# Raw Bass kernel for layernorm, causal attention and RWKV channel mix, pipelined over batches with a three-bank PSUM ring and hand-placed semaphores

A Trainium2 kernel in raw Bass, reviewed for correctness before it was run.

## The reference

~~~python
import numpy as np
import jax
import jax.numpy as jnp
def _softmax(x, axis=-1):
    return jax.nn.softmax(x, axis=axis)
def _gelu(x):
    return jax.nn.gelu(x, approximate=True)
def _silu(x):
    return jax.nn.silu(x)
def _sigmoid(x):
    return jax.nn.sigmoid(x)
def _layernorm(x, axis=-1, eps=1e-05):
    m = jnp.mean(x, axis=axis, keepdims=True)
    v = jnp.var(x, axis=axis, keepdims=True)
    return (x - m) / jnp.sqrt(v + eps)
def _scatter_add(tgt, idx, src, axis=0):
    return tgt.at[idx].add(src)
def _segment_sum(src, seg, n):
    return jax.ops.segment_sum(src, seg, n)
kernel_name = 'mk_prb_d1_jaxref_r4_fd8524'
def setup_inputs(seed: int=0):
    np.random.seed(seed)
    _w = jnp.asarray
    def _L0_attn_setup():
        import jax, jax.numpy as jnp
        import numpy as np
        D_MODEL = 256
        NUM_HEADS = 16
        BATCH = 2
        SEQ = 512
        def _trunc_normal(key, shape, std):
            return jax.random.truncated_normal(key, -3.0, 3.0, shape, dtype=jnp.float32) * std
        key = jax.random.key(seed)
        kx, kq, kk, kv, ko = jax.random.split(key, 5)
        std = (2.0 / (D_MODEL + D_MODEL)) ** 0.5
        return {'X': jax.random.normal(kx, (BATCH, SEQ, D_MODEL), dtype=jnp.float32), 'q_proj': _trunc_normal(kq, (D_MODEL, D_MODEL), std), 'k_proj': _trunc_normal(kk, (D_MODEL, D_MODEL), std), 'v_proj': _trunc_normal(kv, (D_MODEL, D_MODEL), std), 'o_proj': _trunc_normal(ko, (D_MODEL, D_MODEL), std)}
    _L0_attn_in = _L0_attn_setup()
    def _L0_ffn_setup():
        import jax, jax.numpy as jnp
        import numpy as np
        DIM = 256
        def _reference_tuple_inner(x, W_r, W_k, W_v, mu_r, mu_k):
            B, T, C = x.shape
            x_prev = jnp.concatenate([jnp.zeros((B, 1, C), x.dtype), x[:, :-1, :]], axis=1)
            xr = mu_r * x + (1.0 - mu_r) * x_prev
            xk = mu_k * x + (1.0 - mu_k) * x_prev
            r = jax.nn.sigmoid(jnp.einsum('btc,dc->btd', xr, W_r))
            k = jnp.einsum('btc,dc->btd', xk, W_k)
            k_act = jnp.square(jax.nn.relu(k))
            out = r * jnp.einsum('btc,dc->btd', k_act, W_v)
            new_state = x[:, -1, :]
            return (out, new_state)
        key = jax.random.key(seed)
        ks = jax.random.split(key, 6)
        B, T, C = (8, 512, DIM)
        x = jax.random.normal(ks[0], (B, T, C), dtype=jnp.float32)
        s = 1.0 / np.sqrt(C)
        W_r = jax.random.uniform(ks[1], (C, C), jnp.float32, -s, s)
        W_k = jax.random.uniform(ks[2], (C, C), jnp.float32, -s, s)
        W_v = jax.random.uniform(ks[3], (C, C), jnp.float32, -s, s)
        mu_r = jax.random.uniform(ks[4], (C,), jnp.float32)
        mu_k = jax.random.uniform(ks[5], (C,), jnp.float32)
        return {'x': x, 'W_r': W_r, 'W_k': W_k, 'W_v': W_v, 'mu_r': mu_r, 'mu_k': mu_k}
    _L0_ffn_in = _L0_ffn_setup()
    _d = {'L0_attn_X': _L0_attn_in['X'], 'L0_attn_q_proj': _L0_attn_in['q_proj'], 'L0_attn_k_proj': _L0_attn_in['k_proj'], 'L0_attn_v_proj': _L0_attn_in['v_proj'], 'L0_attn_o_proj': _L0_attn_in['o_proj'], 'L0_ffn_W_r': _L0_ffn_in['W_r'], 'L0_ffn_W_k': _L0_ffn_in['W_k'], 'L0_ffn_W_v': _L0_ffn_in['W_v'], 'L0_ffn_mu_r': _L0_ffn_in['mu_r'], 'L0_ffn_mu_k': _L0_ffn_in['mu_k']}
    _x0 = _d['L0_attn_X']
    _d['L0_attn_X'] = jax.random.normal(jax.random.fold_in(jax.random.key(seed), 1), (32, 512, 256), dtype=_x0.dtype)
    del _x0
    return _d
def reference(L0_attn_X, L0_attn_q_proj, L0_attn_k_proj, L0_attn_v_proj, L0_attn_o_proj, L0_ffn_W_r, L0_ffn_W_k, L0_ffn_W_v, L0_ffn_mu_r, L0_ffn_mu_k):
    def _L0_attn_ref(X, q_proj, k_proj, v_proj, o_proj):
        import jax, jax.numpy as jnp
        import numpy as np
        D_MODEL = 256
        NUM_HEADS = 16
        BATCH = 2
        SEQ = 512
        def _trunc_normal(key, shape, std):
            return jax.random.truncated_normal(key, -3.0, 3.0, shape, dtype=jnp.float32) * std
        B, S, D = X.shape
        H = NUM_HEADS
        d_k = D // H
        q_w = q_proj.reshape(H, d_k, D)
        k_w = k_proj.reshape(H, d_k, D)
        v_w = v_proj.reshape(H, d_k, D)
        o_w = o_proj.reshape(D, H, d_k).transpose(1, 0, 2)
        q = jnp.einsum('hkd,bsd->bhsk', q_w, X)
        k = jnp.einsum('hkd,bsd->bhsk', k_w, X)
        v = jnp.einsum('hkd,bsd->bhsk', v_w, X)
        scale = 1.0 / jnp.sqrt(jnp.asarray(d_k, dtype=X.dtype))
        scores = jnp.einsum('bhqk,bhsk->bhqs', q, k) * scale
        causal = jnp.tril(jnp.ones((S, S), dtype=bool))
        scores = jnp.where(causal, scores, jnp.asarray(-jnp.inf, dtype=scores.dtype))
        attn = jax.nn.softmax(scores, axis=-1)
        attn_out = jnp.einsum('bhqs,bhsk->bhqk', attn, v)
        return jnp.einsum('hdv,bhsv->bsd', o_w, attn_out)
    def _L0_ffn_ref(x, W_r, W_k, W_v, mu_r, mu_k):
        import jax, jax.numpy as jnp
        import numpy as np
        DIM = 256
        def _reference_tuple_inner(x, W_r, W_k, W_v, mu_r, mu_k):
            B, T, C = x.shape
            x_prev = jnp.concatenate([jnp.zeros((B, 1, C), x.dtype), x[:, :-1, :]], axis=1)
            xr = mu_r * x + (1.0 - mu_r) * x_prev
            xk = mu_k * x + (1.0 - mu_k) * x_prev
            r = jax.nn.sigmoid(jnp.einsum('btc,dc->btd', xr, W_r))
            k = jnp.einsum('btc,dc->btd', xk, W_k)
            k_act = jnp.square(jax.nn.relu(k))
            out = r * jnp.einsum('btc,dc->btd', k_act, W_v)
            new_state = x[:, -1, :]
            return (out, new_state)
        return _reference_tuple_inner(x, W_r, W_k, W_v, mu_r, mu_k)[0]
    x = L0_attn_X
    xn = _layernorm(x, axis=-1)
    x = x + _L0_attn_ref(xn, L0_attn_q_proj, L0_attn_k_proj, L0_attn_v_proj, L0_attn_o_proj) + _L0_ffn_ref(xn, L0_ffn_W_r, L0_ffn_W_k, L0_ffn_W_v, L0_ffn_mu_r, L0_ffn_mu_k)
    return x
_drawn_inputs = setup_inputs
def setup_inputs(seed=0):
    import zlib
    import numpy as np
    out = dict(_drawn_inputs(seed))
    spreads = {}
    factors = {'L0_ffn_W_r': 3.214, 'L0_ffn_mu_r': 6.459}
    for name, (base, spread) in spreads.items():
        noise = np.random.default_rng([zlib.crc32(name.encode()), seed]).standard_normal(out[name].shape)
        drawn = base * np.exp(spread * noise) if base else spread * noise
        out[name] = jnp.asarray(drawn.astype(out[name].dtype))
    for name, factor in factors.items():
        out[name] = (out[name] * factor).astype(out[name].dtype)
    return out
~~~

## The kernel

A first version; none has passed the check yet.

The kernel computes x + attention(layernorm(x)) + channel_mix(layernorm(x)) for 32 batches, with all five engines running the same schedule of slots and ordering themselves through semaphores. Projections use a high and low float32r split of both operands. Softmax shifts come from a first pass of masked row maxima, which is placed in a spare contraction row of the stacked queries. The maxima of one batch overlap the scores, exponentials and value products of the batch before it. Three rotating PSUM banks, counted by `filled` and `drained`, serve all the other products.

~~~python
import concourse.bass as bass
from concourse import mybir
from contextlib import ExitStack
def attention_and_channel_mix(
    nc: bass.Bass,
    x: bass.AP,
    wq_t: bass.AP,
    wk_t: bass.AP,
    wv_t: bass.AP,
    wo_t: bass.AP,
    fr_t: bass.AP,
    fk_t: bass.AP,
    fv_t: bass.AP,
    mu: bass.AP,
    out: bass.AP,
):
    f32 = mybir.dt.float32
    f32r = mybir.dt.float32r
    bf16 = mybir.dt.bfloat16
    ALU = mybir.AluOpType
    ACT = mybir.ActivationFunctionType
    AX = mybir.AxisListType.X
    BATCH, SEQ, D = x.shape
    P = 128
    HEADS = 16
    DH = D // HEADS
    TILES = SEQ // P
    CH = D // P
    PAIRS = HEADS // 2
    GROUPS = 4
    HALF = P // 2
    SHIFT_ROW = 3 * DH
    VW = DH + 1
    SCALE = float(DH) ** -0.5
    EPS = 1e-5
    MASKED = -1.0e38
    UNITS = []
    for g in range(GROUPS):
        heads4 = [(pair, par) for pair in (2 * g, 2 * g + 1) for par in range(2)]
        UNITS += [(0, pair, par) for pair, par in heads4]
        UNITS += [(1, pair, par) for pair, par in heads4]
        UNITS += [(2, pair, None) for pair in (2 * g, 2 * g + 1)]
    NU = len(UNITS)
    GU = NU // GROUPS
    LOTS = [(g * GU + a, g * GU + z) for g in range(GROUPS) for a, z in ((0, 4), (4, 8), (8, 10))]
    NL = len(LOTS)
    LAG = 2
    NPB = 8
    NSB = 3
    lot_of = [n for n, (a, z) in enumerate(LOTS) for _ in range(a, z)]
    NR = 3
    A_SLOTS = NU + 1
    P_LIST = ["xT0", "xT1", "q0", "q1", "k0", "k1", "v0", "v1", "kf0", "kf1", "r0", "r1", "wv0", "wv1"]
    F_LIST = ["ot0", "ot1", "ot2", "ot3", "oc0", "oc1", "op0", "op1"]
    C_LIST = ["xT0", "xT1", "q0", "q1", "k0", "k1", "v0", "v1", "ot0", "ot1", "ot2", "ot3",
              "kf0", "kf1", "oc0", "oc1", "r0", "r1", "op0", "op1", "wv0", "wv1"]
    TURN = A_SLOTS + len(C_LIST)
    PRO = 2 * len(P_LIST) + A_SLOTS
    assert TURN % NR == 0 and PRO % NR == 0
    class Stage:
        def __init__(self, first, b, names):
            self.first, self.b, self.names = first, b, names
        def slot(self, name):
            g = self.first + (name if isinstance(name, int) else self.names.index(name))
            return g % NR, self.b * (TURN // NR) + g // NR
    def wait(eng, sem, value):
        if not (isinstance(value, int) and value <= 0):
            eng.wait_ge(sem, value)
    ctx = ExitStack()
    with ctx:
        def sb(name, shape, dt):
            return ctx.enter_context(nc.sbuf_tensor(name, shape, dt))
        def sem(name):
            return ctx.enter_context(nc.semaphore(name))
        q_stack = [sb(f"q_stack{p}", [P, 2, PAIRS, SEQ], f32r) for p in range(2)]
        k_stack = [sb(f"k_stack{p}", [P, PAIRS, SEQ], f32r) for p in range(2)]
        v_ones = [sb(f"v_ones{p}", [P, TILES, HEADS, VW], f32) for p in range(2)]
        probs = sb("probs", [P, NPB, SEQ], f32)
        relu_k = probs[:, 0:2, :]
        gate = probs[:, 2:4, :]
        o_cols = sb("o_cols", [P, GROUPS, SEQ], f32)
        split_a = sb("split_a", [P, 2, CH, SEQ], f32r)
        split_b = sb("split_b", [P, 2, CH, SEQ], f32r)
        xs = sb("xs", [P, 2, CH, SEQ + 2], f32r)
        x_in = sb("x_in", [P, TILES, D], f32)
        rows = sb("rows", [P, TILES, D], f32)
        acc = [sb(f"acc{p}", [P, TILES, D], f32) for p in range(2)]
        weight = {n: sb(f"w_{n}", [P, 2, CH, D], f32r)
                  for n in ("q", "k", "v", "o", "ra", "rb", "ka", "kb", "fv")}
        ident = sb("ident", [P, P], f32)
        ident_h = sb("ident_h", [P, P], bf16)
        mask_h = sb("mask_h", [P, P], bf16)
        maxes = sb("maxes", [P, 2, PAIRS, TILES], f32)
        shifts = sb("shifts", [2 * PAIRS * TILES, P], f32)
        zeros = sb("zeros", [PAIRS * TILES, P], f32)
        ones = sb("ones", [PAIRS * TILES, P], f32)
        mus = sb("mus", [P, 2, CH], f32)
        one_minus_mus = sb("one_minus_mus", [P, 2, CH], f32)
        stats = sb("stats", [P, TILES, 6], f32)
        mean_var = sb("mean_var", [P, TILES, 2], f32)
        neg_mean = sb("neg_mean", [P, TILES], f32)
        var_eps = sb("var_eps", [P, TILES], f32)
        rstd = sb("rstd", [P, TILES], f32)
        minus_half = sb("minus_half", [P, TILES], f32)
        inv_den = sb("inv_den", [P, TILES, HEADS], f32)
        bank = [ctx.enter_context(nc.psum_tensor(f"bank{n}", [P, SEQ], f32)) for n in range(NR)]
        score = [ctx.enter_context(nc.psum_tensor(f"score{n}", [P, SEQ], f32)) for n in range(NSB)]
        attn = [ctx.enter_context(nc.psum_tensor(f"attn{n}", [P, SEQ], f32)) for n in range(2)]
        weights_in, mus_in, ones_in = sem("weights_in"), sem("mus_in"), sem("ones_in")
        cleared, consts_ready, setup_step = sem("cleared"), sem("consts_ready"), sem("setup_step")
        x_loaded, x_used = sem("x_loaded"), sem("x_used")
        bn_ready, moments_ready, ln_scalars, rstd_ready, rows_ready = (
            sem("bn_ready"), sem("moments_ready"), sem("ln_scalars"), sem("rstd_ready"), sem("rows_ready"))
        filled = [sem(f"filled{n}") for n in range(NR)]
        drained = [sem(f"drained{n}") for n in range(NR)]
        x_hi, qk_hi, o_hi = sem("x_hi"), sem("qk_hi"), sem("o_hi")
        relu_ready, act_hi, squared, act_split = sem("relu_ready"), sem("act_hi"), sem("squared"), sem("act_split")
        gate_ready, mixed, acc_ready = sem("gate_ready"), sem("mixed"), sem("acc_ready")
        inv_ready = sem("inv_ready")
        q_stacked, k_stacked, shift_in, stored = sem("q_stacked"), sem("k_stacked"), sem("shift_in"), sem("stored")
        score_filled, exp_done, masked, lot_done, o_copied = (
            sem("score_filled"), sem("exp_done"), sem("masked"), sem("lot_done"), sem("o_copied"))
        QD, KD = 16 * (2 * CH * 0 + 6 + 2), 16 * 6
        def schedule(do_ab, do_c):
            do_c(Stage(0, 0, P_LIST), None, 0, 0)
            do_ab(Stage(len(P_LIST), 0, None), None, 0, 1)
            do_c(Stage(len(P_LIST) + A_SLOTS, 0, P_LIST), None, 1, 1)
            def turn(b, parity):
                do_ab(Stage(PRO, b, None), b, b + 1, parity)
                do_c(Stage(PRO + A_SLOTS, b, C_LIST), b, b + 2, parity)
            turn(0, 0)
            turn(1, 1)
            return turn
        def epilogue(do_ab, do_c):
            last = BATCH - 2
            end = PRO + TURN * last
            do_ab(Stage(end, 0, None), last, last + 1, 0)
            do_c(Stage(end + A_SLOTS, 0, F_LIST), last, None, 0)
            do_ab(None, last + 1, None, 1)
            do_c(Stage(end + A_SLOTS + len(F_LIST), 0, F_LIST), last + 1, None, 1)
        def run(eng, do_ab, do_c):
            turn = schedule(do_ab, do_c)
            with eng.Fori(1, (BATCH - 2) // 2) as i:
                turn(i * 2, 0)
                turn(i * 2 + 1, 1)
            epilogue(do_ab, do_c)
        block = ctx.enter_context(nc.Block())
        @block.sync
        def _(sp):
            for n, w in enumerate((wq_t, wk_t, wv_t, wo_t, fr_t, fk_t, fv_t)):
                sp.dma_start(probs[:, n, :], w).then_inc(weights_in, 16)
            sp.dma_start(mus[:, :, :], mu).then_inc(mus_in, 16)
            def load_x(b):
                sp.dma_start(x_in[:, :, :], x[bass.ds(b, 1), :, :].rearrange("b (t p) d -> p (b t) d", p=P)
                             ).then_inc(x_loaded, 16)
            load_x(0)
            sp.wait_ge(cleared, 3)
            for p in range(2):
                for par in range(2):
                    r = HALF * par + SHIFT_ROW
                    sp.dma_start(k_stack[p][r:r + 1, :, :].bitcast(f32), ones[:, :]).then_inc(ones_in, 16)
            def do_ab(st, b, c, parity):
                if c is None:
                    return
                bank_n, uses = st.slot(NU)
                sp.wait_ge(drained[bank_n], uses + 1)
                for par in range(2):
                    r, rows_n = HALF * par + SHIFT_ROW, PAIRS * TILES
                    sp.dma_start(q_stack[1 - parity][r:r + 1, par, :, :].bitcast(f32),
                                 shifts[par * rows_n:(par + 1) * rows_n, :]).then_inc(shift_in, 16)
            def do_c(st, b, c, parity):
                if c is not None:
                    qs, ks = q_stack[parity], k_stack[parity]
                    if b is not None:
                        sp.wait_ge(score_filled, NU * (b + 1))
                        sp.wait_ge(shift_in, 32 * (b + 1))
                    for par in range(2):
                        r = HALF * par + SHIFT_ROW
                        sp.dma_start(qs[r:r + 1, par, :, :].bitcast(f32), zeros[:, :]).then_inc(q_stacked, 16)
                    for names, src, terms, done in ((("q0", "q1"), split_a, (0, 0, 1), q_stacked),
                                                    (("k0", "k1"), split_b, (0, 1, 0), k_stacked)):
                        for name in names:
                            bank_n, uses = st.slot(name)
                            sp.wait_ge(drained[bank_n], uses + 1)
                        for par in range(2):
                            for n, part in enumerate(terms):
                                r = HALF * par + DH * n
                                dst = (qs[r:r + DH, par, :, :] if src is split_a else ks[r:r + DH, :, :])
                                sp.dma_start(dst.bitcast(f32),
                                             src[HALF * par:HALF * (par + 1), part, :, :].bitcast(f32)
                                             ).then_inc(done, 16)
                if b is not None:
                    bank_n, uses = st.slot("op1")
                    sp.wait_ge(drained[bank_n], uses + 1)
                    sp.dma_start(out[bass.ds(b, 1), :, :].rearrange("b (t p) d -> p (b t) d", p=P),
                                 acc[parity][:, :, :]).then_inc(stored, 16)
                if c is not None and not (isinstance(c, int) and c == BATCH - 1):
                    sp.wait_ge(x_used, 2 * (c + 1))
                    load_x(c + 1)
            def turn_end(turn):
                turn(BATCH - 4, 0)
                turn(BATCH - 3, 1)
            turn = schedule(do_ab, do_c)
            with sp.Fori(1, (BATCH - 2) // 2 - 1) as i:
                turn(i * 2, 0)
                turn(i * 2 + 1, 1)
            turn_end(turn)
            epilogue(do_ab, do_c)
            sp.wait_ge(stored, 16 * BATCH)
        @block.gpsimd
        def _(pool):
            nc.gpsimd.memset(zeros[:, :], 0.0).then_inc(cleared, 1)
            nc.gpsimd.memset(ones[:, :], 1.0).then_inc(cleared, 1)
            nc.gpsimd.memset(minus_half[:, :], -0.5).then_inc(consts_ready, 1)
            nc.gpsimd.memset(ident[:, :], 1.0).then_inc(consts_ready, 1)
            nc.gpsimd.memset(ident_h[:, :], 1.0).then_inc(consts_ready, 1)
            nc.gpsimd.memset(mask_h[:, :], 0.0).then_inc(consts_ready, 1)
            pool.wait_ge(consts_ready, 4)
            for m in (ident, ident_h):
                nc.gpsimd.affine_select(out=m[:, :], in_=m[:, :], compare_op=ALU.is_equal, fill=0.0, base=0,
                                        pattern=[[-1, P]], channel_multiplier=1).then_inc(consts_ready, 1)
            nc.gpsimd.affine_select(out=mask_h[:, :], in_=mask_h[:, :], compare_op=ALU.is_ge, fill=MASKED, base=0,
                                    pattern=[[-1, P]], channel_multiplier=1).then_inc(consts_ready, 1)
            def layernorm(c, last_read):
                wait(pool, ln_scalars, 2 * (c + 1))
                nc.gpsimd.tensor_tensor(rstd[:, :], var_eps[:, :], minus_half[:, :], ALU.pow).then_inc(rstd_ready, 1)
                wait(pool, rstd_ready, c + 1)
                if last_read is not None:
                    pool.wait_ge(filled[last_read[0]], last_read[1] + 1)
                for t in range(TILES):
                    nc.gpsimd.tensor_scalar(rows[:, t, :], x_in[:, t, :], neg_mean[:, t:t + 1], rstd[:, t:t + 1],
                                            ALU.add, ALU.mult).then_inc(rows_ready, 1)
            def do_ab(st, b, c, parity):
                for n, (kind, _, _) in enumerate(UNITS):
                    if b is not None:
                        pool.wait_ge(exp_done, NU * b + n + 1)
                        tile = probs[:, n % NPB, :]
                        if kind == 0:
                            view, pattern = tile[:, 0:P], [[1, P]]
                        else:
                            apart = SEQ - P if kind == 1 else SEQ // 2
                            view = tile.rearrange("p (a k) -> p a k", k=P)[:, 0::apart // P, :]
                            pattern = [[0, 2], [1, P]]
                        nc.gpsimd.affine_select(out=view, in_=view, compare_op=ALU.is_ge, fill=0.0, base=0,
                                                pattern=pattern, channel_multiplier=-1).then_inc(masked, 1)
                    if n == NU // 2 and b is not None and c is not None and not (isinstance(c, int) and c == BATCH - 1):
                        if isinstance(b, int) and b == 0:
                            last = Stage(len(P_LIST) + A_SLOTS, 0, P_LIST).slot("xT1")
                        else:
                            last = Stage(PRO + A_SLOTS - TURN, b, C_LIST).slot("oc1")
                        layernorm(c + 1, last)
                if b is None:
                    layernorm(1, Stage(0, 0, P_LIST).slot("xT1"))
            def do_c(st, b, c, parity):
                if c is None:
                    return
                for m in range(CH):
                    wait(pool, act_hi, CH * c + m + 1)
                    nc.gpsimd.tensor_tensor(relu_k[:, m, :], relu_k[:, m, :], relu_k[:, m, :], ALU.mult
                                            ).then_inc(squared, 1)
                for m in range(2):
                    wait(pool, mixed, 2 * c + m + 1)
                    if b is not None:
                        pool.wait_ge(stored, 16 * (b + 1))
                    nc.gpsimd.tensor_tensor(
                        acc[parity][:, 2 * m:2 * m + 2, :], gate[:, m, :].rearrange("p (t d) -> p t d", t=2),
                        x_in[:, 2 * m:2 * m + 2, :], ALU.add).then_inc(x_used, 1)
            layernorm(0, None)
            run(pool, do_ab, do_c)
        @block.scalar
        def _(act):
            def do_ab(st, b, c, parity):
                for n, (kind, pair, par) in enumerate(UNITS):
                    if b is None:
                        continue
                    act.wait_ge(score_filled, NU * b + n + 1)
                    wait(act, lot_done, NL * b + (lot_of[n - NPB] + 1 if n >= NPB else lot_of[NU + n - NPB] + 1 - NL))
                    nc.scalar.activation(probs[:, n % NPB, :], score[n % NSB][:, :], ACT.Exp).then_inc(exp_done, 1)
                    if n >= GU and n % GU == 5:
                        copy_out(b, n // GU - 1)
                if b is not None:
                    copy_out(b, GROUPS - 1)
                if c is not None:
                    bank_n, uses = st.slot(NU)
                    act.wait_ge(filled[bank_n], uses + 1)
                    wait(act, shift_in, 32 * c)
                    nc.scalar.mul(shifts[:, :], bank[bank_n][0:2 * PAIRS * TILES, 0:P], -1.0
                                  ).then_inc(drained[bank_n], 1)
            def copy_out(b, g):
                act.wait_ge(lot_done, NL * b + 3 * (g + 1))
                nc.scalar.copy(o_cols[:, g, :], attn[g % 2][:, :]).then_inc(o_copied, 1)
            def do_c(st, b, c, parity):
                for name in st.names:
                    kind, m = name[:-1], int(name[-1])
                    if kind in ("ot", "op", "wv"):
                        continue
                    bank_n, uses = st.slot(name)
                    act.wait_ge(filled[bank_n], uses + 1)
                    src = bank[bank_n][:, :]
                    if kind == "xT":
                        nc.scalar.copy(xs[:, 0, m, 2:SEQ + 2], src).then_inc(x_hi, 1)
                    if kind == "q":
                        if m == 0 and c is not None:
                            pass
                        nc.scalar.mul(split_a[:, 0, m, :], src, SCALE).then_inc(qk_hi, 1)
                    if kind == "k":
                        nc.scalar.copy(split_b[:, 0, m, :], src).then_inc(qk_hi, 1)
                    if kind == "v":
                        nc.scalar.copy(v_ones[parity][:, 2 * m:2 * m + 2, :, 0:DH],
                                       src.rearrange("p (t h d) -> p t h d", t=2, h=HEADS)
                                       ).then_inc(drained[bank_n], 1)
                    if kind == "kf":
                        nc.scalar.activation(relu_k[:, m, :], src, ACT.Relu).then_inc(drained[bank_n], 1)
                        act.wait_ge(drained[bank_n], uses + 1)
                        wait(act, k_stacked, KD * (c + 1))
                        nc.scalar.activation(split_b[:, 0, m, :], relu_k[:, m, :], ACT.Square).then_inc(act_hi, 1)
                    if kind == "oc":
                        if c is not None:
                            wait(act, q_stacked, QD * (c + 1))
                        nc.scalar.copy(split_a[:, 0, m, :], src).then_inc(o_hi, 1)
                    if kind == "r":
                        nc.scalar.activation(gate[:, m, :], src, ACT.Tanh, scale=0.5).then_inc(gate_ready, 1)
                        act.wait_ge(gate_ready, 1) if False else None
            run(act, do_ab, do_c)
        @block.vector
        def _(dve):
            steps = [0]
            def step(ins):
                steps[0] += 1
                ins.then_inc(setup_step, 1)
                dve.wait_ge(setup_step, steps[0])
            for p in range(2):
                step(nc.vector.memset(q_stack[p][:, :, :, :].bitcast(f32), 0.0))
                step(nc.vector.memset(k_stack[p][:, :, :].bitcast(f32), 0.0))
                step(nc.vector.memset(v_ones[p][:, :, :, :], 1.0))
                step(nc.vector.memset(attn[p][:, :], 0.0))
            nc.vector.memset(xs[:, :, :, 0:2].bitcast(f32), 0.0).then_inc(cleared, 1)
            dve.wait_ge(weights_in, 16 * 7)
            dve.wait_ge(mus_in, 16)
            step(nc.vector.tensor_scalar(one_minus_mus[:, :, :], mus[:, :, :], -1.0, 1.0, ALU.mult, ALU.add))
            step(nc.vector.tensor_scalar(probs[:, 6, :], probs[:, 6, :], 0.5, None, ALU.mult))
            def split(name, src):
                hi, lo = (weight[name][:, n, :, :] for n in range(2))
                src = src.rearrange("p (c d) -> p c d", c=CH)
                step(nc.vector.tensor_copy(hi, src))
                step(nc.vector.tensor_tensor(lo, src, hi.bitcast(f32), ALU.subtract))
            for n, name in enumerate(("q", "k", "v", "o")):
                split(name, probs[:, n, :])
            split("fv", probs[:, 6, :])
            for n, name in enumerate("rk"):
                for half, factor in (("a", mus), ("b", one_minus_mus)):
                    for c in range(CH):
                        step(nc.vector.tensor_scalar(probs[:, 7, c * D:(c + 1) * D], probs[:, 4 + n, c * D:(c + 1) * D],
                                                     factor[:, n, c:c + 1], None, ALU.mult))
                    split(name + half, probs[:, 7, :])
            def layernorm(c):
                dve.wait_ge(x_loaded, 16 * (c + 1))
                for t in range(TILES):
                    nc.vector.bn_stats(stats[:, t, :], x_in[:, t, :]).then_inc(bn_ready, 1)
                dve.wait_ge(bn_ready, TILES * (c + 1))
                for t in range(TILES):
                    nc.vector.bn_aggr(mean_var[:, t, :], stats[:, t, :]).then_inc(moments_ready, 1)
                dve.wait_ge(moments_ready, TILES * (c + 1))
                wait(dve, rows_ready, TILES * c)
                nc.vector.tensor_scalar(neg_mean[:, :], mean_var[:, :, 0], -1.0, None, ALU.mult).then_inc(ln_scalars, 1)
                nc.vector.tensor_scalar(var_eps[:, :], mean_var[:, :, 1], EPS, None, ALU.add).then_inc(ln_scalars, 1)
            def do_ab(st, b, c, parity):
                if c is not None:
                    for n, (kind, pair, par) in enumerate(UNITS):
                        bank_n, uses = st.slot(n)
                        dve.wait_ge(filled[bank_n], uses + 1)
                        src = bank[bank_n]
                        if kind == 0:
                            ins = nc.vector.tensor_reduce(maxes[:, par, pair, 3:4], src[:, :], AX, ALU.max)
                        if kind == 1:
                            nc.vector.tensor_reduce(maxes[:, par, pair, 2:3], src[:, 0:SEQ - P], AX, ALU.max)
                            ins = nc.vector.tensor_reduce(maxes[:, par, pair, 0:1], src[:, SEQ - P:SEQ], AX, ALU.max)
                        if kind == 2:
                            ins = nc.vector.tensor_reduce(maxes[:, :, pair, 1], src[:, :].rearrange("p (a k) -> p a k", a=2),
                                                          AX, ALU.max)
                        ins.then_inc(drained[bank_n], 1)
                        if n == NU // 4 and b is not None and not (isinstance(c, int) and c == BATCH - 1):
                            layernorm(c + 1)
                if b is None:
                    layernorm(1)
            def do_c(st, b, c, parity):
                for name in st.names:
                    kind, m = name[:-1], int(name[-1])
                    bank_n, uses = st.slot(name)
                    src = bank[bank_n][:, :]
                    if kind == "xT":
                        dve.wait_ge(x_hi, CH * c + m + 1)
                        nc.vector.tensor_tensor(xs[:, 1, m, 2:SEQ + 2], src, xs[:, 0, m, 2:SEQ + 2].bitcast(f32),
                                                ALU.subtract).then_inc(drained[bank_n], 1)
                    if kind == "q":
                        dve.wait_ge(qk_hi, 2 * CH * c + m + 1)
                        nc.vector.scalar_tensor_tensor(split_a[:, 1, m, :], src, SCALE, split_a[:, 0, m, :].bitcast(f32),
                                                       ALU.mult, ALU.subtract).then_inc(drained[bank_n], 1)
                    if kind == "k":
                        dve.wait_ge(qk_hi, 2 * CH * c + CH + m + 1)
                        nc.vector.tensor_tensor(split_b[:, 1, m, :], src, split_b[:, 0, m, :].bitcast(f32),
                                                ALU.subtract).then_inc(drained[bank_n], 1)
                    if kind == "ot":
                        dve.wait_ge(filled[bank_n], uses + 1)
                        per_head = src.rearrange("p (h d) -> p h d", h=HEADS)
                        nc.vector.reciprocal(inv_den[:, m, :], per_head[:, :, DH]).then_inc(inv_ready, 1)
                        dve.wait_ge(inv_ready, TILES * b + m + 1)
                        nc.vector.tensor_tensor(rows[:, m, :].rearrange("p (h d) -> p h d", h=HEADS), per_head[:, :, 0:DH],
                                                inv_den[:, m, :].unsqueeze(2).to_broadcast([P, HEADS, DH]), ALU.mult
                                                ).then_inc(drained[bank_n], 1)
                    if kind == "kf":
                        dve.wait_ge(squared, CH * c + m + 1)
                        nc.vector.tensor_tensor(split_b[:, 1, m, :], relu_k[:, m, :], split_b[:, 0, m, :].bitcast(f32),
                                                ALU.subtract).then_inc(act_split, 1)
                    if kind == "oc":
                        dve.wait_ge(o_hi, CH * b + m + 1)
                        nc.vector.tensor_tensor(split_a[:, 1, m, :], src, split_a[:, 0, m, :].bitcast(f32),
                                                ALU.subtract).then_inc(drained[bank_n], 1)
                    if kind == "op":
                        dve.wait_ge(filled[bank_n], uses + 1)
                        dve.wait_ge(x_used, 2 * (b + 1))
                        nc.vector.tensor_tensor(acc[parity][:, 2 * m:2 * m + 2, :], src.rearrange("p (t d) -> p t d", t=2),
                                                acc[parity][:, 2 * m:2 * m + 2, :], ALU.add).then_inc(drained[bank_n], 1)
                    if kind == "wv":
                        dve.wait_ge(filled[bank_n], uses + 1)
                        dve.wait_ge(gate_ready, 2 * c + m + 1)
                        nc.vector.scalar_tensor_tensor(gate[:, m, :], gate[:, m, :], 1.0, src, ALU.add, ALU.mult
                                                       ).then_inc(mixed, 1)
            layernorm(0)
            run(dve, do_ab, do_c)
        @block.tensor
        def _(pe):
            pe.wait_ge(consts_ready, 7)
            pe.wait_ge(cleared, 3)
            pe.wait_ge(ones_in, 16 * 4)
            pe.wait_ge(setup_step, 1)
            def open_slot(st, name):
                bank_n, uses = st.slot(name)
                if name == "kf0" or not (isinstance(uses, int) and uses == 0):
                    wait(pe, drained[bank_n], uses)
                return bank_n, bank[bank_n]
            def maxima(st, c, n, parity):
                kind, pair, par = UNITS[n]
                qs, ks = q_stack[parity], k_stack[parity]
                bank_n, dst = open_slot(st, n)
                if kind == 0:
                    parts = [(0, SEQ, par, 3)]
                    masks = dst[:, SEQ - P:SEQ], mask_h[:, :]
                if kind == 1:
                    parts = [(0, SEQ - P, par, 2), (SEQ - P, P, par, 0)]
                    masks = dst[:, SEQ // 2:SEQ], mask_h[:, :].unsqueeze(1).to_broadcast([P, 2, P])
                if kind == 2:
                    parts = [(0, SEQ // 2, 0, 1), (SEQ // 2, SEQ // 2, 1, 1)]
                    masks = (dst[:, :].rearrange("p (a k) -> p a k", k=P)[:, 1::2, :],
                             mask_h[:, :].unsqueeze(1).to_broadcast([P, 2, P]))
                for i, (at, keys, pr, tile) in enumerate(parts):
                    nc.tensor.matmul(dst[:, at:at + keys], qs[:, pr, pair, tile * P:(tile + 1) * P], ks[:, pair, 0:keys],
                                     start=(i == 0), stop=False, skip_group_check=True)
                nc.tensor.matmul(masks[0], ident_h[:, :], masks[1], start=False, stop=True, skip_group_check=True
                                 ).then_inc(filled[bank_n], 1)
            def scores(b, n, parity):
                kind, pair, par = UNITS[n]
                qs, ks = q_stack[parity], k_stack[parity]
                dst = score[n % NSB]
                before = n - NSB if n >= NSB else NU - 1 - (NU - 1 - n) % NSB - NU
                wait(pe, exp_done, NU * b + before + 1)
                if kind == 0:
                    parts = [(0, par, 0)]
                if kind == 1:
                    parts = [(0, par, 1), (SEQ - P, par, 3)]
                if kind == 2:
                    parts = [(0, 0, 2), (SEQ // 2, 1, 2)]
                for at, pr, tile in parts:
                    queries = SEQ - tile * P
                    ins = nc.tensor.matmul(dst[:, at:at + queries], ks[:, pair, tile * P:(tile + 1) * P],
                                           qs[:, pr, pair, tile * P:SEQ], start=True, stop=True)
                ins.then_inc(score_filled, 1)
            def lot(b, n, parity):
                first, end = LOTS[n]
                g = n // 3
                if n % 3 == 0:
                    wait(pe, o_copied, GROUPS * b + g - 1)
                pe.wait_ge(masked, NU * b + end)
                todo = []
                for u in range(first, end):
                    kind, pair, par = UNITS[u]
                    if kind == 0:
                        todo += [(0, u, pair, par, 0, 0)]
                    if kind == 1:
                        todo += [(0, u, pair, par, 0, 1), (1, u, pair, par, SEQ - P, 3)]
                    if kind == 2:
                        todo += [(0, u, pair, 0, 0, 2), (0, u, pair, 1, SEQ // 2, 2)]
                todo.sort(key=lambda x: x[0])
                for _, u, pair, par, at, tile in todo:
                    quad = (pair % 2) * 2 + par
                    head = 4 * g + quad
                    queries = SEQ - tile * P
                    ins = nc.tensor.matmul(attn[g % 2][32 * quad:32 * quad + VW, tile * P:SEQ],
                                           v_ones[parity][:, tile, head, :], probs[:, u % NPB, at:at + queries],
                                           start=(tile == 0), stop=(tile == 2), skip_group_check=True)
                ins.then_inc(lot_done, 1)
            def do_ab(st, b, c, parity):
                if c is not None:
                    pe.wait_ge(q_stacked, QD * (c + 1))
                    pe.wait_ge(k_stacked, KD * (c + 1))
                if b is not None:
                    pe.wait_ge(shift_in, 32 * (b + 1))
                todo = list(range(NL))
                for n in range(NU):
                    if c is not None:
                        maxima(st, c, n, 1 - parity)
                    if b is not None:
                        scores(b, n, parity)
                        if todo and LOTS[todo[0]][1] - 1 + LAG <= n:
                            lot(b, todo.pop(0), parity)
                if c is not None:
                    bank_n, dst = open_slot(st, NU)
                    last, uses = st.slot(NU - 1)
                    pe.wait_ge(drained[last], uses + 1)
                    nc.tensor.transpose(dst[0:2 * PAIRS * TILES, 0:P], maxes[:, :, :, :].rearrange("p a b c -> p (a b c)"),
                                        ident[:, :]).then_inc(filled[bank_n], 1)
                if b is not None:
                    for n in todo:
                        lot(b, n, parity)
            def three(dst, a, w, terms, flip):
                n, last = 0, len(terms) * CH - 1
                for ah, wh in ((0, 0), (0, 1), (1, 0)):
                    pass
            def products(dst, pairs):
                for n, (lhs, rhs) in enumerate(pairs):
                    ins = nc.tensor.matmul(dst, lhs, rhs, start=(n == 0), stop=(n == len(pairs) - 1))
                return ins
            SPLIT = ((0, 0), (0, 1), (1, 0))
            def columns(dst, m, sources):
                return products(dst[:, :], [(w[:, pw, c, m * P:(m + 1) * P], a(pa, c))
                                            for pa, pw in SPLIT for a, w in sources for c in range(CH)])
            def tokens(dst, m, sources):
                for i in range(2):
                    cut = slice((2 * m + i) * P, (2 * m + i + 1) * P)
                    ins = products(dst[:, i * D:(i + 1) * D], [(a(pa, c)[:, cut], w[:, pw, c, :])
                                                              for pa, pw in SPLIT for a, w in sources for c in range(CH)])
                return ins
            def now(part, c):
                return xs[:, part, c, 2:SEQ + 2]
            def before(part, c):
                return xs[:, part, c, 1:SEQ + 1]
            def part_a(part, c):
                return split_a[:, part, c, :]
            def part_b(part, c):
                return split_b[:, part, c, :]
            def do_c(st, b, c, parity):
                for name in st.names:
                    kind, m = name[:-1], int(name[-1])
                    bank_n, dst = open_slot(st, name)
                    if kind == "xT":
                        wait(pe, rows_ready, TILES * (c + 1))
                        for t in range(TILES):
                            ins = nc.tensor.transpose(dst[:, t * P:(t + 1) * P], rows[:, t, m * P:(m + 1) * P], ident[:, :])
                    if kind in ("q", "k"):
                        if name == "q0":
                            for x_name in ("xT0", "xT1"):
                                x_bank, uses = st.slot(x_name)
                                pe.wait_ge(drained[x_bank], uses + 1)
                        ins = columns(dst, m, [(now, weight[kind])])
                    if kind == "v":
                        ins = tokens(dst, m, [(now, weight["v"])])
                    if kind == "kf":
                        ins = columns(dst, m, [(now, weight["ka"]), (before, weight["kb"])])
                    if kind == "r":
                        ins = tokens(dst, m, [(now, weight["ra"]), (before, weight["rb"])])
                    if kind == "ot":
                        wait(pe, o_copied, GROUPS * (b + 1))
                        for g in range(GROUPS):
                            ins = nc.tensor.transpose(dst[:, g * P:(g + 1) * P], o_cols[:, g, m * P:(m + 1) * P], ident[:, :])
                    if kind == "oc":
                        for t in range(TILES):
                            if m == 0:
                                t_bank, uses = st.slot(f"ot{t}")
                                pe.wait_ge(drained[t_bank], uses + 1)
                            ins = nc.tensor.transpose(dst[:, t * P:(t + 1) * P], rows[:, t, m * P:(m + 1) * P], ident[:, :])
                    if kind == "op":
                        if m == 0:
                            for o_name in ("oc0", "oc1"):
                                o_bank, uses = st.slot(o_name)
                                pe.wait_ge(drained[o_bank], uses + 1)
                        ins = tokens(dst, m, [(part_a, weight["o"])])
                    if kind == "wv":
                        pe.wait_ge(act_split, CH * (c + 1))
                        ins = tokens(dst, m, [(part_b, weight["fv"])])
                    ins.then_inc(filled[bank_n], 1)
            run(pe, do_ab, do_c)
def kernel(L0_attn_X, L0_attn_q_proj, L0_attn_k_proj, L0_attn_v_proj, L0_attn_o_proj,
           L0_ffn_W_r, L0_ffn_W_k, L0_ffn_W_v, L0_ffn_mu_r, L0_ffn_mu_k):
    import numpy as np
    import concourse.bacc as bacc
    from concourse.bass_utils import run_bass_kernel_spmd
    D, DH, P = 256, 16, 128
    def chunks(w):
        return np.ascontiguousarray(w.reshape(D // P, P, D).transpose(1, 0, 2).reshape(P, -1))
    def arr(a):
        return np.asarray(a)
    def for_stack(w):
        return arr(w).reshape(2, 4, 2, DH, D).transpose(4, 0, 2, 3, 1).reshape(D, D)
    data = {
        "x": arr(L0_attn_X),
        "wq_t": chunks(for_stack(L0_attn_q_proj)),
        "wk_t": chunks(for_stack(L0_attn_k_proj)),
        "wv_t": chunks(arr(L0_attn_v_proj).reshape(2, 4, 2, DH, D).transpose(4, 1, 0, 2, 3).reshape(D, D)),
        "wo_t": chunks(arr(L0_attn_o_proj).reshape(D, 2, 4, 2, DH).transpose(2, 1, 3, 4, 0).reshape(D, D)),
        "fr_t": chunks(arr(L0_ffn_W_r).T),
        "fk_t": chunks(arr(L0_ffn_W_k).T),
        "fv_t": chunks(arr(L0_ffn_W_v).T),
        "mu": np.ascontiguousarray(np.stack([arr(L0_ffn_mu_r), arr(L0_ffn_mu_k)]).reshape(2, D // P, P).transpose(2, 0, 1)),
    }
    nc = bacc.Bacc("TRN2", target_bir_lowering=False, num_devices=1)
    args = {n: nc.dram_tensor(n, a.shape, mybir.dt.from_np(a.dtype), kind="ExternalInput").ap() for n, a in data.items()}
    out = nc.dram_tensor("out", data["x"].shape, mybir.dt.float32, kind="ExternalOutput").ap()
    attention_and_channel_mix(nc, **args, out=out)
    got = run_bass_kernel_spmd(nc, [data], core_ids=[0])
    return got.results[0]["out"]
~~~

## The check

The check is the build for the chip, then a run in the instruction-level simulator with its race detector on. The run must end, and the outputs must be finite and agree with the reference within bounds. The ways it can end:

A. it passes
B. a data race: two accesses to the same memory (SBUF, PSUM or DRAM) that nothing orders, a PSUM bank conflict among them
C. a semaphore race: a wait that different increments can meet, or an increment or clear that is not ordered with a wait and can change what the wait sees
D. deadlock or hang: instructions wait on each other for ever, whether the build finds the cycle, the simulator stops, or the run times out
E. NaN or inf turns up in an output or on the way
F. wrong values: finite, but they differ from the reference by more than the check allows
G. a read of memory that was never written or still holds another tile's data, or an access out of bounds
H. the build refuses the kernel: no space, an operand or instruction that the hardware rules do not allow, or a check of the builder such as low-precision accumulation
I. the chip stops the program with an error

## The review, before the run

The bank ring carries the most risk, because PE may reuse a bank only by count. `open_slot` runs `wait(pe, drained[bank_n], uses)`, where `uses` is the number of earlier slots on that bank. Every slot must therefore raise `drained` exactly once.

**Who raises `drained`**
- DVE raises it for xT, q, k, ot, oc, op and all forty maxima units.
- ACT raises it for v, for kf (on the Relu) and for the maxes transpose.
- For r, ACT runs `nc.scalar.activation(gate[:, m, :], src, ACT.Tanh, scale=0.5).then_inc(gate_ready, 1)`. This raises only `gate_ready`.
- For wv, DVE's `scalar_tensor_tensor` raises only `mixed`, and Pool's following add raises only `x_used`.

No engine raises `drained` for r0, r1, wv0 or wv1.

**The first prologue stage, `Stage(0, 0, P_LIST)`, with slot = index**
- Bank 0 takes xT0 (0), q1 (3), v0 (6), kf1 (9) and wv0 (12). wv0 needs `drained[0] >= 4`, and four increments arrive.
- Bank 1 takes xT1 (1), k0 (4), v1 (7), r0 (10) and wv1 (13). wv1 needs `drained[1] >= 4`, but only xT1, k0 and v1 count, so the value stays at 3.
- Bank 2 takes q0 (2), k1 (5), kf0 (8) and r1 (11). r1 needs 3 and gets 3. The first maxima unit (14) would need 4 and also see 3.

PE therefore stops at wv1 of batch 0. DVE waits for `filled[1] >= 5`. Pool waits for `mixed >= 2`. SP waits for `x_used >= 2` before loading batch 1. ACT goes on to its `do_ab` and waits for the maxes transpose. Nobody left can raise `drained[1]`.

**Is the stall reached?** Each earlier step in the prologue closes.
- Setup: every DVE `step` waits for itself. The weight splits precede `layernorm(0)`, so PE's wait on `rows_ready` covers them, although `pe.wait_ge(setup_step, 1)` alone would not.
- Constants: `consts_ready` gets 4 memsets and then 3 selects, and PE waits for 7. `cleared` gets 3 from Pool and DVE, and the wait is for all 3.
- Layernorm: `bn_ready`, `moments_ready`, `ln_scalars` and `rstd_ready` separate each producer from its reader.
- q and k: DVE waits on `qk_hi`, and SP waits on the `drained` of both chunks before it copies. Eight DMAs give QD = 128 and six give KD = 96.
- kf: ACT waits `k_stacked >= 96` before it overwrites `split_b`. The copies need only k0 and k1, so this wait is met. `squared` and `act_split` then follow in order.
- r0 and wv0: `filled[1]` reaches 4, Tanh writes `gate`, wv0 is mixed and Pool adds once.

No unordered access appears in that stretch. The aliases `relu_k` and `gate` over `probs` are first touched after DVE has finished with the staged weights. ACT and DVE reads of one bank are serialised by `x_hi` and `qk_hi`.

**Space and operands.** The eight PSUM tensors use all eight banks. SBUF comes to 212,736 bytes per partition, against the Trainium SBUF page's usable figure of about 208 KiB (212,992). That is tight and could be refused if the builder reserves a little more. DMAs between differently shaped views match in element count, and the weight permutations agree with pair = 2·p4 + m. The odd float32r offset in `before` is a small build risk.

**Initialisation and numerics.** The stacks, `v_ones`, `attn` and the pads are all set before use. The finite mask of -1e38 fits bf16.

**Later doubt, not reached.** Exp of the next turn overwrites `probs` slots 2 and 3. No wait shown orders that after Pool's read of `gate`.

The place that deserves the least trust is the release of the r and wv banks.

Chances: A 1%, B 3%, C 1%, D 85%, E 1%, F 1%, G 1%, H 6%, I 1%.

Forecast: D

## The result

The version deadlocked.

~~~text
DeadlockException: Deadlock detected!
simulate(): machine quiescent with 17 timeline(s) still parked — deadlock:
  core 0 I-1179: parked on SemWait { wait: SyncWait { sync_type: semaphore, id: 113, ant_name: Some("filled0"), wait_mode: sem_ge_imm, wait_value: Some(19), wait_reg: None }, receive_overhead_ns: 8 }
  core 0 I-1181: parked on DeviceAcquire { device: Engine { engine: Activation, component: WAIT_STAGE }, role: OTHER, parts: DeviceParts { mask: 65535, mode: 0 } }
  core 0 I-1183: parked on DeviceAcquire { device: Engine { engine: Activation, component: WAIT_STAGE }, role: OTHER, parts: DeviceParts { mask: 65535, mode: 0 } }
  core 0 I-1185: parked on DeviceAcquire { device: Engine { engine: Activation, component: WAIT_STAGE }, role: OTHER, parts: DeviceParts { mask: 65535, mode: 0 } }
  core 0 I-1187: parked on DeviceAcquire { device: Engine { engine: Activation, component: WAIT_STAGE }, role: OTHER, parts: DeviceParts { mask: 65535, mode: 0 } }
  core 0 I-1189: parked on DeviceAcquire { device: Engine { engine: Activation, component: WAIT_STAGE }, role: OTHER, parts: DeviceParts { mask: 65535, mode: 0 } }
  core 0 I-1191: parked on DeviceAcquire { device: Engine { engine: Activation, component: WAIT_STAGE }, role: OTHER, parts: DeviceParts { mask: 65535, mode: 0 } }
  core 0 I-1193: parked on DeviceAcquire { device: Engine { engine: Activation, component: WAIT_STAGE }, role: OTHER, parts: DeviceParts { mask: 65535, mode: 0 } }
  core 0 I-1195: parked on DeviceAcquire { device: Engine { engine: Activation, component: WAIT_STAGE }, role: OTHER, parts: DeviceParts { mask: 65535, mode: 0 } }
  core 0 I-2528: parked on SemWait { wait: SyncWait { sync_type: semaphore, id: 114, ant_name: Some("filled1"), wait_mode: sem_ge_imm, wait_value: Some(5), wait_reg: None }, receive_overhead_ns: 11 }
  core 0 I-370: parked on SemWait { wait: SyncWait { sync_type: semaphore, id: 127, ant_name: Some("mixed"), wait_mode: sem_ge_imm, wait_value: Some(2), wait_reg: None }, receive_overhead_ns: 35 }
  core 0 I-372: parked on DeviceAcquire { device: Engine { engine: Pool, component: WAIT_STAGE }, role: OTHER, parts: DeviceParts { mask: 65535, mode: 0 } }
  core 0 I-374: parked on DeviceAcquire { device: Engine { engine: Pool, component: WAIT_STAGE }, role: OTHER, parts: DeviceParts { mask: 65535, mode: 0 } }
  core 0 I-3767: parked on SemWait { wait: SyncWait { sync_type: semaphore, id: 117, ant_name: Some("drained1"), wait_mode: sem_ge_imm, wait_value: Some(4), wait_reg: None }, receive_overhead_ns: 12 }
[cut]
~~~

## The repair

A later version passed the same check. Against the failing version:

~~~diff
--- before.py
+++ after.py
@@ -66,6 +66,8 @@
     def wait(eng, sem, value):
         if not (isinstance(value, int) and value <= 0):
             eng.wait_ge(sem, value)
+    def alone(eng):
+        eng.nop(nofuse=True)
     ctx = ExitStack()
     with ctx:
         def sb(name, shape, dt):
@@ -115,7 +117,6 @@
         drained = [sem(f"drained{n}") for n in range(NR)]
         x_hi, qk_hi, o_hi = sem("x_hi"), sem("qk_hi"), sem("o_hi")
         relu_ready, act_hi, squared, act_split = sem("relu_ready"), sem("act_hi"), sem("squared"), sem("act_split")
-        gate_ready, mixed, acc_ready = sem("gate_ready"), sem("mixed"), sem("acc_ready")
         inv_ready = sem("inv_ready")
         q_stacked, k_stacked, shift_in, stored = sem("q_stacked"), sem("k_stacked"), sem("shift_in"), sem("stored")
         score_filled, exp_done, masked, lot_done, o_copied = (
@@ -173,6 +174,7 @@
                     qs, ks = q_stack[parity], k_stack[parity]
                     if b is not None:
                         sp.wait_ge(score_filled, NU * (b + 1))
+                        alone(sp)
                         sp.wait_ge(shift_in, 32 * (b + 1))
                     for par in range(2):
                         r = HALF * par + SHIFT_ROW
@@ -227,6 +229,7 @@
                 wait(pool, rstd_ready, c + 1)
                 if last_read is not None:
                     pool.wait_ge(filled[last_read[0]], last_read[1] + 1)
+                alone(pool)
                 for t in range(TILES):
                     nc.gpsimd.tensor_scalar(rows[:, t, :], x_in[:, t, :], neg_mean[:, t:t + 1], rstd[:, t:t + 1],
                                             ALU.add, ALU.mult).then_inc(rows_ready, 1)
@@ -234,6 +237,7 @@
                 for n, (kind, _, _) in enumerate(UNITS):
                     if b is not None:
                         pool.wait_ge(exp_done, NU * b + n + 1)
+                        alone(pool)
                         tile = probs[:, n % NPB, :]
                         if kind == 0:
                             view, pattern = tile[:, 0:P], [[1, P]]
@@ -259,7 +263,8 @@
                     nc.gpsimd.tensor_tensor(relu_k[:, m, :], relu_k[:, m, :], relu_k[:, m, :], ALU.mult
                                             ).then_inc(squared, 1)
                 for m in range(2):
-                    wait(pool, mixed, 2 * c + m + 1)
+                    bank_n, uses = st.slot(f"wv{m}")
+                    pool.wait_ge(drained[bank_n], uses + 1)
                     if b is not None:
                         pool.wait_ge(stored, 16 * (b + 1))
                     nc.gpsimd.tensor_tensor(
@@ -275,6 +280,8 @@
                         continue
                     act.wait_ge(score_filled, NU * b + n + 1)
                     wait(act, lot_done, NL * b + (lot_of[n - NPB] + 1 if n >= NPB else lot_of[NU + n - NPB] + 1 - NL))
+                    if n in (0, 2) and not (isinstance(b, int) and b == BATCH - 1):
+                        act.wait_ge(act_split if n == 0 else x_used, 2 * (b + 2))
                     nc.scalar.activation(probs[:, n % NPB, :], score[n % NSB][:, :], ACT.Exp).then_inc(exp_done, 1)
                     if n >= GU and n % GU == 5:
                         copy_out(b, n // GU - 1)
@@ -300,8 +307,6 @@
                     if kind == "xT":
                         nc.scalar.copy(xs[:, 0, m, 2:SEQ + 2], src).then_inc(x_hi, 1)
                     if kind == "q":
-                        if m == 0 and c is not None:
-                            pass
                         nc.scalar.mul(split_a[:, 0, m, :], src, SCALE).then_inc(qk_hi, 1)
                     if kind == "k":
                         nc.scalar.copy(split_b[:, 0, m, :], src).then_inc(qk_hi, 1)
@@ -319,8 +324,7 @@
                             wait(act, q_stacked, QD * (c + 1))
                         nc.scalar.copy(split_a[:, 0, m, :], src).then_inc(o_hi, 1)
                     if kind == "r":
-                        nc.scalar.activation(gate[:, m, :], src, ACT.Tanh, scale=0.5).then_inc(gate_ready, 1)
-                        act.wait_ge(gate_ready, 1) if False else None
+                        nc.scalar.activation(gate[:, m, :], src, ACT.Tanh, scale=0.5).then_inc(drained[bank_n], 1)
             run(act, do_ab, do_c)
         @block.vector
         def _(dve):
@@ -358,6 +362,7 @@
                 for t in range(TILES):
                     nc.vector.bn_stats(stats[:, t, :], x_in[:, t, :]).then_inc(bn_ready, 1)
                 dve.wait_ge(bn_ready, TILES * (c + 1))
+                alone(dve)
                 for t in range(TILES):
                     nc.vector.bn_aggr(mean_var[:, t, :], stats[:, t, :]).then_inc(moments_ready, 1)
                 dve.wait_ge(moments_ready, TILES * (c + 1))
@@ -423,9 +428,10 @@
                                                 acc[parity][:, 2 * m:2 * m + 2, :], ALU.add).then_inc(drained[bank_n], 1)
                     if kind == "wv":
                         dve.wait_ge(filled[bank_n], uses + 1)
-                        dve.wait_ge(gate_ready, 2 * c + m + 1)
+                        r_bank, r_uses = st.slot(f"r{m}")
+                        dve.wait_ge(drained[r_bank], r_uses + 1)
                         nc.vector.scalar_tensor_tensor(gate[:, m, :], gate[:, m, :], 1.0, src, ALU.add, ALU.mult
-                                                       ).then_inc(mixed, 1)
+                                                       ).then_inc(drained[bank_n], 1)
             layernorm(0)
             run(dve, do_ab, do_c)
         @block.tensor
@@ -517,15 +523,12 @@
                     bank_n, dst = open_slot(st, NU)
                     last, uses = st.slot(NU - 1)
                     pe.wait_ge(drained[last], uses + 1)
+                    alone(pe)
                     nc.tensor.transpose(dst[0:2 * PAIRS * TILES, 0:P], maxes[:, :, :, :].rearrange("p a b c -> p (a b c)"),
                                         ident[:, :]).then_inc(filled[bank_n], 1)
                 if b is not None:
                     for n in todo:
                         lot(b, n, parity)
-            def three(dst, a, w, terms, flip):
-                n, last = 0, len(terms) * CH - 1
-                for ah, wh in ((0, 0), (0, 1), (1, 0)):
-                    pass
             def products(dst, pairs):
                 for n, (lhs, rhs) in enumerate(pairs):
                     ins = nc.tensor.matmul(dst, lhs, rhs, start=(n == 0), stop=(n == len(pairs) - 1))
~~~

## Which parts matter

Each of these was run through the same check:

- only the part of the repair at lines 278 to 304 (from `nc.scalar.activation(probs[:, n % NPB, :], score[n % NSB][:, :], ACT.E`) of the failing version: deadlocked, as before
- the repair without its part at lines 176 to 230 (from `sp.wait_ge(shift_in, 32 * (b + 1))`) of the failing version: passed the check
- the repair without its part at lines 278 to 304 (from `nc.scalar.activation(probs[:, n % NPB, :], score[n % NSB][:, :], ACT.E`) of the failing version: failed with a data race ("RaceCondition: Single-core race (core 0) / WRITE(probs) without proper synchronization with prior op READ(probs) which is Pool instruction #31, but this WRITE is only synchronized with Pool instructions through #30. / Prior Instruction I-392 :  PL TensorTensor wait:S[drained1]>=23 out=[dt.float32@acc1_set:[[1024, 128], [1, 512]]] in=[dt.float32@probs_set+1024:[[4096, 128], [1, 512]], dt.float32@x_in_set:[[1024, 128], [1, 512]]] op=AluOpType.add  update:S[x_used]++1")

## Why

**The fault.** `open_slot` lets PE reuse a bank after `wait(pe, drained[bank_n], uses)`, where `uses` counts all earlier slots on that bank. Every slot must therefore raise `drained` once, but two kinds never do. ACT's r line is `nc.scalar.activation(gate[:, m, :], src, ACT.Tanh, scale=0.5).then_inc(gate_ready, 1)`. DVE's wv product ends in `.then_inc(mixed, 1)`.

**Order of events in the first stage, `Stage(0, 0, P_LIST)`.**
- Bank 1 serves xT1 (slot 1), k0 (4), v1 (7), r0 (10) and wv1 (13).
- xT1, k0 and v1 raise `drained1` to 3. PE fills r0, ACT reads it, and only `gate_ready` rises.
- PE completes wv0 on bank 0, whose four earlier slots all released.
- PE reaches wv1. Slot 13 gives 13 // 3 = 4 uses, so it waits for `drained1 >= 4`. This is the parked I-3767.

The release that is missing belongs to r0, which stands before wv1 in code order and has already run. No instruction issues that increment, and every later increment of `drained1` needs a product that PE would issue after this wait.

**The other parked waits follow from PE's.**
- DVE needs wv1 filled: `filled1 >= 5`.
- Pool needs DVE's second product: `mixed >= 2`.
- ACT has moved on to the maxes transpose, slot 14 + 40 = 54. That is bank 0 with 18 earlier uses, so it waits for `filled0 >= 19`.

The ACT and Pool entries at `WAIT_STAGE` are queued behind these waits. The list is cut, so SP's wait is not seen.

**What removes the deadlock.** Tanh and the wv product now end in `.then_inc(drained[bank_n], 1)`. By the count, the r release frees wv1. It also frees the first maxima unit, slot 14, which needs `drained2 >= 4`. The wv release is needed at slot 15, which wants `drained0 >= 5`. DVE's wait for Tanh and Pool's wait for the product move to the same semaphores, because `gate_ready` and `mixed` are gone. This is a cure, since the release follows the last read of the bank.

**A second fault lay behind the first.** The repair without lines 278 to 304 passed the deadlock and failed with a race on `probs`. Its Pool instruction waits for `drained1 >= 23`. In the third stage, wv0 is slot 55 + 12 = 67, on bank 1 with 22 earlier uses. It is therefore Pool's read of `gate[:, 0, :]`, which is `probs` slot 2, for batch 1. The racing write fits the Exp of unit 2 in the first turn, because the new `x_used` wait at n = 2, with value 2 * (0 + 2) = 4, covers this read and the second add of batch 1. Those lines alone still deadlocked, so they are needed against the race and do not cure the deadlock.

The `act_split` wait at n = 0 looks redundant. PE already waits for `act_split` at wv before it issues the scores that Exp awaits. Leaving it out alone was not run.

**What has nothing to do with it.** The `alone` calls on SP and in Pool's layernorm were left out together, and the check still passed. The removed `three`, `pass` lines and `acc_ready` did nothing. The other three `alone` calls were not tested separately, and neither were the release lines by themselves. That the release lines cure the deadlock rests on the count.

## On a chip

The deadlock would hang a chip too: r0's release is issued by no instruction, and every later increment of `drained1` depends on PE passing this wait. The Trainium skill's "Debugging Trainium Hangs" lists unsatisfiable semaphore waits as a cause of kernel hangs. The race behind it could let Exp overwrite `gate` before Pool adds it, giving wrong values; that rests on the code and the race report, not on a chip run.

## The review in hindsight

The review was right, and the deciding step was to list the producer of `drained` for every slot kind and then count bank 1. It wrote that "wv1 needs `drained[1] >= 4`, but only xT1, k0 and v1 count, so the value stays at 3." The tool shows that wait, together with the predicted `filled[1] >= 5` and `mixed >= 2`. Its remark that ACT would wait for the maxes transpose matches `filled0 >= 19`.

It also saw the second fault. "No wait shown orders that after Pool's read of `gate`" is the race that appeared once the deadlock was gone. It rightly put this later in time than the deadlock, so the letter was not affected.

One small slip: it said of the `k_stacked` copies that they "need only k0 and k1". SP runs in order and handles the q copies first, so the wait also needs q0 and q1 drained. Both are drained earlier, so nothing changed. Its worries about SBUF space and the odd float32r offset did not come true: this version built and ran, and the repaired one passed with the same buffers.

## What to carry to other kernels

Where a ring's reuse wait counts all earlier uses, list every kind of use and find the line that raises the release counter for it. A reader that signals its result only on another semaphore has not raised the release counter.
Count the first few slots of each bank with real numbers; here the fourteenth slot was enough.
A deadlock can hide a later race, so check buffers that alias one another, such as `gate` over `probs`, for an order between the old reader and the new writer before trusting a repair.
